# A change to a kernel

A Trainium2 kernel in raw Bass. Each change is traced through the code before it is run; then its result is given, and at the end why.

## The inputs

From the reference program:

~~~python
kernel_name = 'mk_decoder_postln_d1_seqx_r8_4dee4f'
~~~

The reference program's inputs, by name, type and shape:

~~~text
x: float32 [16, 56, 128]
ctx_768: float32 [16, 1500, 96]
L0_attn_in_proj_w: float32 [128, 288]
L0_attn_conv_w: float32 [4, 1, 288]
L0_attn_conv_b: float32 [288]
L0_attn_theta: float32 [1, 1, 32, 4, 4]
L0_attn_decay_slopes: float32 [28]
L0_attn_anchor_slopes: float32 [4]
L0_attn_score_scale: float32 [32]
L0_attn_deriv_logits: float32 [3]
L0_attn_norm_scale: float32 [32]
L0_attn_W_re: float32 [16, 4]
L0_attn_W_im: float32 [16, 4]
L0_attn_out_proj_w: float32 [128, 128]
L0_xattn_Wq: float32 [128, 128]
L0_xattn_bq: float32 [128]
L0_xattn_Wk: float32 [96, 128]
L0_xattn_bk: float32 [128]
L0_xattn_Wv: float32 [96, 128]
L0_xattn_bv: float32 [128]
L0_ffn_Wr: float32 [8, 128]
L0_ffn_br: float32 [8]
L0_ffn_W1: float32 [8, 512, 128]
L0_ffn_b1: float32 [8, 512]
L0_ffn_W2: float32 [8, 128, 512]
L0_ffn_b2: float32 [8, 128]
L0_ffn_gamma: float32 [128]
L0_ffn_beta: float32 [128]
~~~

## The kernel

This version passes the check below. Parts that the changes do not touch are left out, as marked.

~~~python
from contextlib import ExitStack
from math import log, pi, sqrt
import numpy as np
import concourse.bass as bass
from concourse import mybir
ALU = mybir.AluOpType
ACT = mybir.ActivationFunctionType
AX = mybir.AxisListType
F32 = mybir.dt.float32
F16 = mybir.dt.float16
I32 = mybir.dt.int32
U32 = mybir.dt.uint32
B, L, D = 16, 56, 128
K, H, M = 32, 4, 4
TAPS = 4
SK, DC = 1500, 96
E, F = 8, 512
# ... lines 18 to 20 left out
HW = HB * L
PAIRS = B // 2
PT = 2 * L
PPH = PAIRS // HALVES
GAP = 64
GT = GAP + L
KP, KC = 125, 12
KR = 128
SN = 500
SB = SK // SN
FC = F // 128
WS = 16.0
SLOTS = 3
XP = PAIRS - 1
TS = 128
REGION = -(-XP * PT // TS)
EXTRA = (2 * XP * PT - 2) // TS
TILES = E + EXTRA
ROWS = (E * REGION + 1) * TS
ROW = D + 2
PATTERN = 14
NOWHERE = 1 << 20
BK = 128
BIAS_ROWS = 40
# ... lines 45 to 52 stand in the diff
TURN = 6.283185
LN_EPS = 1e-5
V_DOWN = 20
FIRST = [("w_in", 3 * D), ("conv_b", 3), ("theta", M), ("slope", 1), ("dist", L), ("score_scale", 1), ("deriv", 3),
         ("norm_scale", 2 * M), ("w_ri", 2 * M * H), ("group_of", K)]
SMALL = [("group_mask", D), ("ident", D), ("w_out", D), ("w_qT", D),
         ("b_q", 1), ("w_k", DC + 1), ("w_v", D), ("w_r", E), ("b_r", E), ("gamma", D), ("beta", D), ("iota", E),
# ... lines 60 to 62 left out
    at, n = {}, 0
    for name, width in names:
        at[name] = (n, n + width)
# ... lines 66 to 69 left out
        self.eng, self.sem, self.base, self.n = eng, sem, 0, 0
    def turn(self, base):
        self.base, self.n = base, 0
    def mark(self, ins):
        ins.then_inc(self.sem, 1)
        self.n += 1
        return self.base + self.n
    def need(self, value):
        self.eng.wait_ge(self.sem, value)
def decoder_kernel(nc, x_T, x_tok, ctx, ctx_T, first, conv_w, small, half, ones, bias, w_1, w_2, slots, ret, out):
    with ExitStack() as stack:
        def sb(name, shape, dt=F32):
            return stack.enter_context(nc.sbuf_tensor(name, shape, dt))
        def sem(name):
            return stack.enter_context(nc.semaphore(name))
        bank = stack.enter_context(nc.psum_tensor("bank", [128, 8, 512], F32))
# ... lines 86 to 90 left out
        def par(name, rows=128):
# ... lines 92 to 105 left out
        xpad = sb("xpad", [128, B, L + TAPS - 1])
        xtok = sb("xtok", [PT, PAIRS, D])
        x1 = sb("x1", [PT, PAIRS, D])
        rows_late = sb("rows_late", [128, 2 * PAIRS * D])
        x2 = rows_late[0:PT, 0:PAIRS * D].rearrange("p (i d) -> p i d", i=PAIRS)
        x2b = rows_late[0:PT, PAIRS * D:].rearrange("p (i d) -> p i d", i=PAIRS)
        turned_late = sb("turned_late", [128, 2 * T])
        x2T = turned_late[:, 0:2 * PT].rearrange("p (s t) -> p s t", s=2)
        x7 = turned_late[:, 2 * PT:3 * PT].bitcast(F16).rearrange("p (w t) -> p w t", w=2)
# ... lines 115 to 118 left out
        ph_0 = sb("ph_0", [128, M, HW])
# ... lines 120 to 123 left out
        home = sb("home", [128, 2 * work])
        terms, sums = home[:, 0:work], home[:, work:]
        home16 = home[:].bitcast(F16).rearrange("p (e w s n) -> p e w s n", e=E, w=2, s=2)
        poly = [sb("poly_0", [128, HW])[:], y_gated[:, 1, :]]
        ctx_slot = sb("ctx_slot", [KR, SLOTS, 2, KC, DC])
        ctxT_all = sb("ctxT_slot", [128, SLOTS * 2 * SK])
        ctxT_slot = ctxT_all[0:DC + 1].rearrange("p (s j k) -> p s j k", s=SLOTS, j=2)
        w_qk = sb("w_qk", [128, DC + 1])
        qk_all = w_conv[:].rearrange("p g k n -> p (g k n)")[0:DC + 1, 0:T + GAP - L]
        neg_max = sb("neg_max", [128, 1])
        u_sb = sb("u_sb", [GT, DC + 1])
# ... lines 135 to 154 stand in the diff
        at4, n4 = places(HALF)
        half_sb = sb("half_sb", [128, n4], F16)
# ... lines 157 to 159 left out
        rows = mix[0:PT].rearrange("p x c w -> p (x c w)")[:, 0:XP * 2 * ROW].rearrange("p (i w n) -> p i w n", i=XP, w=2)
# ... lines 161 to 249 left out
        a_s, a_max, a_exp, a_t = sem("scores_done"), sem("max_done"), sem("weights_done"), sem("weights_turned")
        a_et2, s_ys = sem("last_turned_read"), sem("y_summed")
        a_et, a_pv, a_u = sem("turned_read"), sem("context_sum_done"), sem("context_sum_read")
        a_ut, a_utsb, a_r = sem("context_sum_turned"), sem("context_sum_turned_read"), sem("values_done")
# ... lines 254 to 259 stand in the diff
        s_half = sem("half_constants_loaded")
        m_wh, m_wl = sem("expert_weights_high"), sem("expert_weights_split")
# ... lines 262 to 266 left out
        r_scat = sem("rows_scattered")
        r_cnt, r_map = sem("expert_counts_done"), sem("tile_map_ready")
        r_chosen = sem("choices_compared")
        m_rw7 = sem("last_pair_weights_ready")
        t_x7h, t_x7 = sem("last_pair_high_ready"), sem("last_pair_split")
# ... lines 272 to 279 left out
        m_x2b = sem("x2_plus_beta_ready")
# ... lines 281 to 287 left out
        Z = {cg: n for n, cg in enumerate(Z_ORDER)}
        Y_BANK, SS_BANK, O_BANK = (6, 7), (7, 6), (3, 7)
        X1_PARTS = (range(0, 1), range(1, PPH), range(PPH, PAIRS))
        T_BANK, QK_BANK = (4, 3, 7), (6, 5, 7)
        SUM_BANK, TURN_BANK = 5, 6
        def pairs_done(n):
            return sum(kind == "pair" for kind, _ in SEQUENCE[:n + 1])
        def tiles_done(n):
# ... lines 296 to 302 stand in the diff
            sp_.dma_start(first_sb[:], first).then_inc(s_in, 16)
            def taps(g):
# ... lines 305 to 307 left out
            def tokens(c):
                sp_.dma_start(xpad[:, c * HB:(c + 1) * HB], x_T[:, c * HB:(c + 1) * HB]).then_inc(s_xT[c], 16)
# ... lines 310 to 315 left out
            sp_.dma_start(ctxT_all[DC:DC + 1], ones).then_inc(s_ones, 16)
            def ctx_pair(i):
                s = i % SLOTS
                for j in range(2):
                    sp_.dma_start(ctxT_slot[0:DC, s, j, :], ctx_T[2 * i + j]).then_inc(s_ctxT[s], 16)
# ... lines 321 to 325 left out
            def load_w(which, e, s):
                src = (w_1, w_2)[which][e]
                sp_.dma_start(w_raw[:, s, which, :], src).then_inc(s_w[RAW * which + s], 16)
# ... lines 329 to 376 left out
        def _(pe):
            def keep_warm(n, to=O_BANK[0]):
                for _ in range(n):
                    mm = pe.matmul(bank[:, to, 0:HW // 2], reset[:, 0:D], reset[:, 0:HW // 2], start=True,
                                   stop=True)
                return mm
# ... lines 383 to 392 left out
            def group_sums(c, n, ks=(0, 1)):
# ... lines 394 to 399 left out
                if ks[-1] == 1:
                    mm.then_inc(s_y, 1)
            def group_squares(c, first, last, done):
# ... lines 403 to 407 left out
                if last == 2 * M:
                    mm.then_inc(s_ss, 1)
            def project_out(c):
# ... lines 411 to 414 left out
                mm.then_inc(s_o, 1)
            def turn_x1(n):
                pe.wait_ge(s_x1, n + 1)
                for j in X1_PARTS[n]:
                    k = j - X1_PARTS[n][0]
                    mm = pe.transpose(bank[:, T_BANK[n], k * PT:(k + 1) * PT], x1[:, j, :], ident[0:PT, 0:PT])
                mm.then_inc(s_x1t, 1)
# ... lines 422 to 426 left out
            def scores(i):
# ... lines 428 to 430 left out
                for n in range(SB):
                    for j, rows in ((0, GAP), (1, L)):
                        at = i * PT + j * L
                        mm = pe.matmul(bank[j * GAP:j * GAP + rows, n, 0:SN], qk_all[:, at:at + rows],
# ... lines 435 to 469 stand in the diff
                pe.wait_ge(a_x2, i + 1)
                pe.wait_ge(a_utsb, i + 1)
                pe.transpose(bank[:, TURN_BANK, 384:384 + PT], x2[:, i, :], ident[0:PT, 0:PT]).then_inc(a_x2t, 1)
            def logits(i):
                pe.wait_ge(a_x2T, i + 2)
                if i >= 2:
                    pe.wait_ge(r_lg, i)
                if i in (2, 4):
                    pe.wait_ge(r_rk, i // 2)
                if i >= 5:
                    pe.wait_ge(r_rk, i - 2)
                pe.matmul(logit_at[i], x2T[:, i % 2, :], par("w_r"), start=True, stop=True).then_inc(r_log, 1)
            def ranks(n):
                pairs = GROUPS[n]
                a, b = pairs[0], pairs[-1] + 1
                def before(j, start=False, stop=False):
                    to = max(a, j + 1)
# ... lines 487 to 494 left out
                mm = pe.matmul(rank_at[n], before16[:], sel[:, a:b, :], start=(a == 0), stop=(b == a + 1))
                for j in range(a, b - 1):
                    mm = before(j, stop=(j == b - 2))
                mm.then_inc(r_rank, 1)
            def totals():
                for j in range(XP):
                    mm = pe.matmul(total_at, ones16[0:PT, 0:32], sel[:, j, :], start=(j == 0), stop=(j == XP - 1))
                mm.then_inc(r_cnt, 1)
            def attend_turn(i):
                pe.wait_ge(a_exp, i + 1)
                scores(i + 1)
                if i >= 2:
                    turn_x2(i - 2)
                if i == 1:
                    pe.wait_ge(s_fold, 1)
                    pe.wait_ge(a_et2, 1)
# ... lines 511 to 520 stand in the diff
                turn_weights(i, 1)
                if i == 2:
                    query_keys(2)
                if i:
                    turn_sum(i - 1)
                turn_weights(i, 2)
                if i == 0:
# ... lines 528 to 565 stand in the diff
            group_sums(0, 0)
            group_sums(0, 1)
            pe.wait_ge(s_xv, 1)
            pe.wait_ge(s_phase, 1)
            keep_warm(4, 0)
# ... lines 571 to 614 left out
            def hidden(n):
# ... lines 616 to 618 left out
                if kind == "pair":
                    pe.wait_ge(t_x7, 1)
# ... lines 621 to 628 left out
                for f in range(FC):
                    to = bank[:, n % 3, f * TS:f * TS + cols]
                    at = slice(f * 128, (f + 1) * 128)
                    pe.matmul(to, b1_hl[:, at], b[:, 0:cols], start=True, stop=False)
                    for m, (part, half) in enumerate(((0, 0), (0, 1), (1, 0))):
                        mm = pe.matmul(to, w[:, 0, part, at], x[:, half, 0:cols], start=False, stop=(m == 2))
                mm.then_inc(t_h, 1)
            def outs(n):
# ... lines 637 to 639 left out
                to = bank[0:cols, 4 + n % 3, 0:D]
# ... lines 641 to 645 left out
                pe.matmul(to, b[:, 0:cols], b2_hl[:], start=True, stop=False)
                for h_, part, done in ((hh, 0, t_hh), (hh, 1, t_hh), (hl, 0, t_hl)):
                    pe.wait_ge(done, n + 1)
                    for f in range(FC):
                        mm = pe.matmul(to, h_[:, n % 3, f, 0:cols], w[:, 1, part, f * D:(f + 1) * D], start=False,
# ... lines 651 to 667 stand in the diff
                return pe.matmul(bank[0:PT, SUM_AT[q], 0:width], ident[0:PT, 0:PT], rows_, start=start, stop=stop)
            pe.wait_ge(t_hl, len(SEQUENCE))
            for q in range(4):
                w = slice(2 * q, min(2 * q + 2, XP))
                summed(q, x2[:, w, :], (w.stop - w.start) * D, start=True)
# ... lines 673 to 676 left out
        def _(act):
# ... lines 678 to 680 left out
            nc.scalar.activation(sp[:, 1:2], sp[:, 0:1], ACT.Exp, scale=-1.0).then_inc(s_sp, 1)
# ... lines 682 to 686 left out
            nc.scalar.activation(time_w[:], par("dist"), ACT.Exp, scale=sp[:, 3:4]).then_inc(s_sp, 1)
# ... lines 688 to 692 left out
            def read_scores(c):
                act.wait_ge(s_z, Z[c, SCORE] + 1)
                act.wait_ge(s_sd, 3)
                nc.scalar.activation(sc[:, c, :], bank[:, Z[c, SCORE], 0:HW], ACT.Identity, bias=sbias[:],
                                     scale=par("score_scale")).then_inc(s_sc, 1)
# ... lines 698 to 735 left out
            def inv_std(own_, var, tmp, to, done):
                a = own_.mark(nc.scalar.activation(tmp, var, ACT.Ln, bias=cst[0:PT, C_EPS:C_EPS + 1]))
                own_.need(a)
                nc.scalar.activation(to, tmp, ACT.Exp, scale=-0.5).then_inc(done, 1)
# ... lines 740 to 743 left out
            def x1T_copy(n):
                act.wait_ge(s_x1t, n + 1)
                a, b = X1_PARTS[n][0] * PT, (X1_PARTS[n][-1] + 1) * PT
                nc.scalar.copy(x1T[:, a:b], bank[:, T_BANK[n], 0:b - a]).then_inc(s_x1T, 1)
            def folded_query_weights():
                act.wait_ge(a_wqk, 1)
                nc.scalar.copy(w_qk[:], bank[:, 7, 0:DC + 1]).then_inc(a_wqksb, 1)
                nc.scalar.activation(qkbias[:], bank[0:DC + 1, 7, 128:129], ACT.Copy, scale=1.0 / sqrt(D)
                                     ).then_inc(a_wqksb, 1)
            def queried_keys(n):
                act.wait_ge(a_qk, n + 1)
                a, b = X1_PARTS[n][0] * PT, (X1_PARTS[n][-1] + 1) * PT
                nc.scalar.activation(qk_all[:, a:b], bank[0:DC + 1, QK_BANK[n], 0:b - a], ACT.Identity,
                                     bias=qkbias[:], scale=1.0 / sqrt(D)).then_inc(a_qksb, 1)
            loop = Own(act, loop_a)
            def weights_exp(i):
                s = i % 2
                act.wait_ge(a_max, i + 1)
                nc.scalar.activation(exp_sb[s].rearrange("q (n k) -> q n k", n=SB), bank[0:GT, 0:SB, 0:SN], ACT.Exp,
# ... lines 763 to 769 stand in the diff
                nc.scalar.copy(uT_sb[:].rearrange("d (j l) -> d j l", j=2),
                               bank[0:DC + 1, TURN_BANK, 256:256 + 2 * GAP]
# ... lines 772 to 778 stand in the diff
                a = own.mark(nc.scalar.activation(tsm[:, 1, w], tsm[:, 0, w], ACT.Exp))
                own.need(a)
                a = own.mark(nc.scalar.activation(tsm[:, 2, w], tsm[:, 1, w], ACT.Ln, bias=cst[0:PT, C_ONE:C_ONE + 1]))
                own.need(a)
                act.wait_ge(r_dest, 1)
                nc.scalar.activation(rows[:, w, 0, D], tsm[:, 2, w], ACT.Exp, scale=-1.0,
                                     bias=cst[0:PT, C_ROUTE:C_ROUTE + 1]).then_inc(r_exp, 1)
# ... lines 786 to 794 stand in the diff
                own.need(a)
                a = own.mark(nc.scalar.activation(tsm[:, 2, XP:], tsm[:, 1, XP:], ACT.Ln,
                                                  bias=cst[0:PT, C_ONE:C_ONE + 1]))
                own.need(a)
                nc.scalar.activation(tsm[:, 3, XP:], tsm[:, 2, XP:], ACT.Exp, scale=-1.0,
                                     bias=cst[0:PT, C_ROUTE:C_ROUTE + 1]).then_inc(r_exp, 1)
            def high_rows(i):
                act.wait_ge(r_dest, 1)
                act.wait_ge(a_x2, i + 1)
                nc.scalar.activation(rows16[:, i, :, 0:D], x2[:, i, :].unsqueeze(1).broadcast_to([PT, 2, D]),
                                     ACT.Copy).then_inc(r_hi, 1)
            def split_high(which, e):
                if e == 0:
# ... lines 808 to 817 stand in the diff
                    weights_exp(i + 1)
                if i == 1:
# ... lines 820 to 831 stand in the diff
                if i == 2:
                    queried_keys(2)
                if i:
# ... lines 835 to 849 stand in the diff
            read_scores(0)
            exponentials(0)
            act.preload_act_table_set("silu_and_others")
# ... lines 853 to 870 left out
            queried_keys(0)
            mix_inv_std(1)
            x1T_copy(1)
# ... lines 874 to 893 stand in the diff
                act.wait_ge(t_h, n + 1)
                if n >= 3:
# ... lines 896 to 898 left out
            def turned_tile(t):
                act.wait_ge(t_T, t + 1)
                act.wait_ge(t_h, at_tile(t - 3) + 1)
                nc.scalar.copy(xT[:, t % 3].rearrange("p w t -> p (w t)"), turn16[t % 2][:, 0:2 * TS]).then_inc(t_xa, 1)
            def weighted(n):
# ... lines 904 to 907 left out
                nc.scalar.activation(out_st[:, t % OB, :], bank[:, 4 + n % 3, 0:D], ACT.Copy,
                                     scale=xs[:, t, D:D + 1]).then_inc(t_os, 1)
            hidden_high(0)
            for n in range(len(SEQUENCE)):
                if HEAD <= n + 2 < HEAD + TILES and SEQUENCE[n + 2][1] >= E:
# ... lines 913 to 921 stand in the diff
                w = slice(2 * q, 2 * q + 2)
                act.wait_ge(f_var2 if second else f_var, q + 1)
                inv_std(own, mv[:, w, 1], lnv[:, w], rstd2[:, w] if second else rstd[:, w],
                        f_rstd2 if second else f_rstd)
            def final_norm(q):
                act.wait_ge(f_bias, q + 1)
                for j in (2 * q, 2 * q + 1):
                    ins = nc.scalar.activation(x1[:, j, :], acc[:, j, :], ACT.Identity, bias=nmr[:, j:j + 1],
                                               scale=rstd2[:, j:j + 1])
# ... lines 931 to 944 left out
        def _(dve):
# ... lines 946 to 1130 left out
            def x2T_copy(i):
                dve.wait_ge(a_x2t, i + 1)
                if i >= 2:
                    dve.wait_ge(r_log, i - 1)
                V.tensor_copy(x2T[:, i % 2, :], bank[:, TURN_BANK, 384:384 + PT]).then_inc(a_x2T, 1)
            def logit_read(a, b):
                dve.wait_ge(r_log, b)
                V.tensor_tensor(logit[:, a:b, :], bank[0:PT, 7, a * E:b * E].rearrange("p (i e) -> p i e", e=E),
                                par("b_r", PT).unsqueeze(1).broadcast_to([PT, b - a, E]), ALU.add).then_inc(r_lg, b - a)
            def top_two(a, b):
                w = slice(a, b)
                dve.wait_ge(r_lg, b)
                for i in range(a, b):
                    V.max(top[:, i, :], logit[:, i, :]).then_inc(r_top, 1)
                dve.wait_ge(r_top, b)
                V.tensor_tensor(tsm[:, 0, w], top[:, w, 1], top[:, w, 0], ALU.subtract).then_inc(r_diff, 1)
                for i in range(a, b):
                    V.max_index(topi[:, i, :], top[:, i, :], logit[:, i, :]).then_inc(r_idx, 1)
# ... lines 1149 to 1200 left out
            def inverse(i):
                s = i % 2
                dve.wait_ge(a_exp, i + 1)
                V.reciprocal(rden[:, s:s + 1], den[:, s:s + 1]).then_inc(a_rden, 1)
            def sum_copy(i):
# ... lines 1206 to 1230 stand in the diff
                    logit_read(0, 2)
                    top_two(0, 2)
                elif i >= 4:
                    logit_read(i - 2, i - 1)
                if i == 5:
                    top_two(2, 4)
                if i in (6, 7):
                    top_two(i - 2, i - 1)
            def compared(i):
                if i in (3, 5):
# ... lines 1241 to 1261 stand in the diff
                    dens.append(denominator(1, scan_weights()))
                    variance(1)
                if i == 2:
                    mixed_norm(2)
# ... lines 1266 to 1281 stand in the diff
                    scan_y(1)
# ... lines 1283 to 1317 stand in the diff
                choose(XP, PAIRS)
                dve.wait_ge(r_chosen, len(GROUPS) + 1)
                dve.wait_ge(r_exp, len(GROUPS) + 1)
                own.mark(V.tensor_scalar(rw7[:, 0, :], chosen[:, XP, 0], tsm[:, 3, XP:], None, ALU.mult))
                m = own.mark(V.tensor_scalar(rw7[:, 1, :], chosen[:, XP, 1], tsm[:, 3, XP:], tsm[:, 1, XP:], ALU.mult,
                                             ALU.mult))
                own.need(m)
                V.tensor_tensor(rw7[:, 2, :], rw7[:, 0, :], rw7[:, 1, :], ALU.add).then_inc(m_rw7, 1)
            def turned_tile(t):
                dve.wait_ge(t_T, t + 1)
                if t >= 3:
                    dve.wait_ge(t_h, at_tile(t - 3) + 1)
                V.tensor_copy(xT[:, t % 3].rearrange("p w t -> p (w t)"), turn16[t % 2][:, 0:2 * TS]).then_inc(t_xv, 1)
            def hidden_low(n):
                kind, k = SEQUENCE[n]
                cols = PT if kind == "pair" else TS
                dve.wait_ge(t_hh, n + 1)
                if n >= 3:
                    dve.wait_ge(t_o, n - 2)
                V.scalar_tensor_tensor(hl[:, n % 3, :, 0:cols], bank[:, n % 3, :].rearrange("p (f t) -> p f t", f=FC)
                                       [:, :, 0:cols], 0.0, hh[:, n % 3, :, 0:cols], ALU.max, ALU.subtract
                                       ).then_inc(t_hl, 1)
# ... lines 1340 to 1346 left out
            def split_low(which, e):
                dve.wait_ge(m_wl, 2 * e + which)
                dve.wait_ge(m_wh, 2 * e + which + 1)
                V.scalar_tensor_tensor(home16[:, e, which, 1, :], w_raw[:, e % RAW, which, :], WS,
                                       home16[:, e, which, 0, :], ALU.mult, ALU.subtract).then_inc(m_wl, 1)
            def pair_out(n):
                e = SEQUENCE[n][1]
                dve.wait_ge(t_o, n + 1)
                if e == 0:
                    dve.wait_ge(m_rw7, 1)
                else:
# ... lines 1358 to 1383 stand in the diff
                if HEAD + E - 3 <= n < HEAD + TILES - 3:
                    staged(n - (HEAD + E - 3))
            def summed_at(j):
                if j == XP:
# ... lines 1388 to 1399 left out
            def last_sum(q):
                dve.wait_ge(m_x2b, PAIRS)
# ... lines 1402 to 1434 left out
        def _(pool):
            G = nc.gpsimd
            G.memset(pattern, 0.0).then_inc(s_pat0, 1)
            pool.wait_ge(s_pat0, 1)
            G.memset(pattern[:, :, D + 1:].bitcast(U32), NOWHERE).then_inc(s_pat, 1)
            G.memset(b1_hl[:], 0.0)
            G.memset(b2_hl[:], 0.0).then_inc(s_bz, 1)
            def low_rows(i):
                pool.wait_ge(r_hi, i + 1)
                G.tensor_tensor(rows16[:, i, :, D:2 * D], x2[:, i, :].unsqueeze(1).broadcast_to([PT, 2, D]),
                                rows16[:, i, :, 0:D], ALU.subtract).then_inc(r_row, 1)
            def plus_beta(i):
                pool.wait_ge(a_x2, i + 1)
                G.tensor_tensor(x2b[:, i, :], x2[:, i, :], par("beta", PT), ALU.add).then_inc(m_x2b, 1)
            def split_low(which, e):
                pool.wait_ge(m_wh, 2 * e + which + 1)
                G.tensor_tensor(home16[:, e, which, 1, :], w_raw[:, e % RAW, which, :], home16[:, e, which, 0, :],
                                ALU.subtract).then_inc(m_wl, 1)
            def second_weights(n):
                w = slice(GROUPS[n][0], GROUPS[n][-1] + 1)
                pool.wait_ge(r_exp, n + 1)
                G.tensor_tensor(rows[:, w, 1, D], rows[:, w, 0, D], tsm[:, 1, w], ALU.mult).then_inc(r_wt, 1)
            def scatter(i, w):
                n = [i in g for g in GROUPS].index(True)
                pool.wait_ge(s_init, 16 * (E * REGION // PATTERN + 1))
                pool.wait_ge(r_row, i + 1)
                pool.wait_ge(r_slot, n + 1)
                pool.wait_ge(r_wt, n + 1)
                G.indirect_dma_start(slots[:], bass.IndirectOffsetOnAxis(ap=slot_i[:, i, w:w + 1], axis=0),
# ... lines 1464 to 1515 stand in the diff
                pool.wait_ge(t_os, t + 1)
                G.indirect_dma_start(ret[:], bass.IndirectOffsetOnAxis(ap=xs_u[:, t, D + 1:D + 2], axis=0),
                                     out_st[:, t % OB, :], None, bounds_check=2 * XP * PT - 1, oob_is_err=False
                                     ).then_inc(t_sc[t % OB], 16)
    return nc
def kernel(x, ctx_768, L0_attn_in_proj_w, L0_attn_conv_w, L0_attn_conv_b, L0_attn_theta, L0_attn_decay_slopes,
# ... lines 1522 to 1529 left out
    def rows(a):
# ... lines 1531 to 1576 left out
    for at in (0, 32):
# ... lines 1578 to 1603 left out
~~~

## The check

Each version is built for the chip and then run in the instruction-level simulator with its race detector on. The run must end, and the outputs must be finite and agree with the reference within bounds. A version can fail by a data race, a semaphore race, a deadlock, NaN or inf, wrong values, a read of memory that it has not written, or a refusal by the build. The simulator fills memory that was never written with NaN and refuses most reads of bytes that still belong to an earlier tile.

## Change 1, to the kernel above

~~~diff
--- before.py
+++ after.py
@@ -45,8 +45,9 @@
 GROUPS = (range(0, 2), range(2, 4), range(4, 5), range(5, 6), range(6, 7))
 OB = 4
 XB = 3
-RAW = 4
-HEAD = 4
+RAW = 5
+HEAD = 5
+POOL_SPLITS = 5
 SEQUENCE = [("pair", e) for e in range(HEAD)] + [("tile", t) for t in range(TILES)] + [("pair", e) for e in
                                                                                       range(HEAD, E)]
 MAGIC = 1.5 * 2.0 ** 23
@@ -135,20 +136,22 @@
         uT_sb = sb("uT_sb", [DC + 1, PT])
         den = sb("den", [GT, 2])
         rden = sb("rden", [GT, 2])
-        res = sb("res", [PT, D])
+        res = sb("res", [PT, 2, D])
         stat = sb("stat", [PT, PAIRS, 6])
         mv = sb("mv", [PT, PAIRS, 2])
         lnv = sb("lnv", [PT, PAIRS])
         rstd = sb("rstd", [PT, PAIRS])
-        attend_rstd = sb("attend_rstd", [PT, 1])
-        attend_lnv = sb("attend_lnv", [PT, 1])
-        attend_mv = sb("attend_mv", [PT, 2])
-        attend_stat = sb("attend_stat", [PT, 6])
+        attend_rstd = sb("attend_rstd", [PT, 2])
+        attend_lnv = sb("attend_lnv", [PT, 2])
+        attend_mv = sb("attend_mv", [PT, 2, 2])
+        attend_stat = sb("attend_stat", [PT, 2, 6])
         exp_sb = [x.rearrange("p m w -> p (m w)")[0:GT, 0:SK]
                   for x in (pc_0[:], convw_sb[:].rearrange("p g k n -> p g (k n)"))]
-        expT_sb = ph_0[0:KP].rearrange("p m w -> p (m w)")[:, 0:KC * GT].rearrange("p (c q) -> p c q", c=KC)
+        expT_sb = [x[0:KP, 0:KC * GT].rearrange("p (c q) -> p c q", c=KC)
+                   for x in [ph_0[:].rearrange("p m w -> p (m w)")] * (PAIRS - 1) + [home[:, (E - 2) * 2 * F:]]]
         w_raw = sb("w_raw", [128, RAW, 2, F])
         pattern = w_raw[:].rearrange("p s w n -> p (s w n)")[:, 0:PATTERN * ROW].rearrange("p (r w) -> p r w", r=PATTERN)
+        idle = xpad[:].rearrange("p b l -> p (b l)")[:, F + D:F + D + 300]
         bias_raw = xpad[:].rearrange("p b l -> p (b l)")[:, 0:F + D]
         b1_hl = sb("b1_hl", [BK, F], F16)
         b2_hl = sb("b2_hl", [BK, D], F16)
@@ -254,6 +257,7 @@
         a_vr, a_rden = sem("values_read_off_psum"), sem("inverse_sum_ready")
         a_res, a_rstd, a_x2 = sem("attended_stats_ready"), sem("attend_rstd_ready"), sem("x2_ready")
         a_x2t, a_x2T = sem("x2_turned"), sem("x2T_ready")
+        s_pause = sem("pause_over")
         s_pat0, s_pat, s_init = sem("pattern_cleared"), sem("empty_slot_pattern_set"), sem("empty_slots_written")
         s_bz, s_bias, s_bhi = sem("expert_bias_cleared"), sem("expert_bias_loaded"), sem("expert_bias_high")
         s_blo = sem("expert_bias_low")
@@ -296,7 +300,8 @@
             return sum(kind == "tile" for kind, _ in SEQUENCE[:n + 1])
         def at_tile(t):
             return SEQUENCE.index(("tile", t))
-        THIRD_BANK = [6] + [3] * (PAIRS - 1)
+        TURNED_BANK = [(3, 4, 6)] + [(3, 4, 3)] * (PAIRS - 2) + [(0, 1, 3)]
+        SUM_BANKS = [SUM_BANK] * (PAIRS - 1) + [2]
         C_EPS, C_HALFPI, C_FACTOR, C_ONE, C_ROUTE = range(5)
         @block.sync
         def _(sp_):
@@ -435,35 +440,38 @@
                                        ctxT_slot[:, s, j, n * SN:(n + 1) * SN], start=True, stop=True)
                 mm.then_inc(a_s, 1)
             def turn_weights(i, third):
-                if third == 2 and THIRD_BANK[i] == 3:
+                to = TURNED_BANK[i][third]
+                if third == 2 and to == TURNED_BANK[i][0]:
                     pe.wait_ge(a_et, 2 * i + 1)
-                to = (3, 4, THIRD_BANK[i])[third]
                 for c in range(4 * third, 4 * third + 4):
                     mm = pe.transpose(bank[0:KP, to, (c % 4) * GT:(c % 4 + 1) * GT],
                                       exp_sb[i % 2][:, c * KP:(c + 1) * KP], ident[0:GT, 0:GT])
                 mm.then_inc(a_t, 1)
-            def context_sum(i):
+            def context_sum(i, chunks=range(KC)):
                 s = i % SLOTS
-                if i:
+                if i < PAIRS - 1 and i:
                     pe.wait_ge(a_vr, i)
                 pe.wait_ge(a_et2, i + 1)
                 pe.wait_ge(a_et, 2 * i + 2)
                 pe.wait_ge(s_ctx[s], 32 * (i // SLOTS + 1))
-                for c in range(KC):
+                for c in chunks:
                     for j, rows in ((0, GAP), (1, L)):
-                        mm = pe.matmul(bank[j * GAP:j * GAP + rows, SUM_BANK, 0:DC],
-                                       expT_sb[:, c, j * GAP:j * GAP + rows], ctx_slot[0:KP, s, j, c, :],
+                        mm = pe.matmul(bank[j * GAP:j * GAP + rows, SUM_BANKS[i], 0:DC],
+                                       expT_sb[i][:, c, j * GAP:j * GAP + rows], ctx_slot[0:KP, s, j, c, :],
                                        start=(c == 0), stop=(c == KC - 1))
-                mm.then_inc(a_pv, 1)
+                if chunks[-1] == KC - 1:
+                    mm.then_inc(a_pv, 1)
             def turn_sum(i):
                 if i == 0:
                     pe.wait_ge(s_v, 2)
                 else:
-                    pe.wait_ge(a_x2T, i + 1)
+                    pe.wait_ge(a_x2T, min(i + 1, PAIRS - 1))
                 pe.wait_ge(a_u, i + 1)
                 pe.transpose(bank[0:DC + 1, TURN_BANK, 256:256 + GT], u_sb[:], ident[0:GT, 0:GT]).then_inc(a_ut, 1)
             def values(i):
                 pe.wait_ge(a_utsb, i + 1)
+                if i == PAIRS - 1:
+                    pe.wait_ge(a_vr, i)
                 pe.matmul(bank[0:PT, SUM_BANK, 128:128 + D], uT_sb[:], par("w_v", DC + 1), start=True,
                           stop=True).then_inc(a_r, 1)
             def turn_x2(i):
@@ -511,10 +519,10 @@
                     group_squares(1, 0, 2, 4)
                     group_squares(1, M, M + 2, 5)
                     group_squares(1, M + 2, 2 * M, 6)
+                if i in (4, 6):
+                    ranks((4, 6).index(i))
                 if i:
                     context_sum(i - 1)
-                if i in (4, 6):
-                    ranks((4, 6).index(i))
                 if i == 2:
                     turn_x1(2)
                 turn_weights(i, 0)
@@ -528,38 +536,35 @@
                     group_sums(1, 1)
                 if i == 1:
                     project_out(1)
+                if i:
+                    values(i - 1)
                 if i == 3:
                     logits(0)
                 if i >= 3:
                     logits(i - 2)
-                if i:
-                    values(i - 1)
             def last_turn():
-                context_sum(PAIRS - 2)
+                p, q = PAIRS - 2, PAIRS - 1
+                pe.wait_ge(a_exp, PAIRS)
+                turn_weights(q, 0)
+                turn_weights(q, 1)
+                context_sum(p)
+                turn_x2(p - 1)
                 ranks(2)
-                turn_x2(PAIRS - 3)
-                pe.wait_ge(a_exp, PAIRS)
-                turn_weights(PAIRS - 1, 0)
-                turn_weights(PAIRS - 1, 1)
-                turn_sum(PAIRS - 2)
-                logits(PAIRS - 3)
-                turn_weights(PAIRS - 1, 2)
-                values(PAIRS - 2)
-                keep_warm(1, 0)
-                context_sum(PAIRS - 1)
+                turn_weights(q, 2)
+                context_sum(q, range(0, KC // 2))
+                turn_sum(p)
+                logits(p - 1)
+                context_sum(q, range(KC // 2, KC))
+                values(p)
+                turn_sum(q)
                 ranks(3)
-                turn_x2(PAIRS - 2)
-                keep_warm(2, 0)
-                logits(PAIRS - 2)
-                turn_sum(PAIRS - 1)
-                keep_warm(1, 0)
-                values(PAIRS - 1)
-                ranks(4)
-                totals()
-                keep_warm(4, 0)
-                turn_x2(PAIRS - 1)
-                keep_warm(1, 0)
-                logits(PAIRS - 1)
+                values(q)
+                keep_warm(1, 4)
+                turn_x2(p)
+                keep_warm(1, 4)
+                logits(p)
+                turn_x2(q)
+                keep_warm(1, 4)
             pe.wait_ge(s_par, 16)
             pe.matmul(bank[:, 7, 0:DC + 1], par("w_qT"), par("w_k"), start=True, stop=True)
             pe.matmul(bank[0:DC + 1, 7, 128:129], par("w_k"), par("b_q"), start=True, stop=True).then_inc(a_wqk, 1)
@@ -651,17 +656,17 @@
                                        stop=(h_ is hl and f == FC - 1))
                 mm.then_inc(t_o, 1)
             pe.wait_ge(s_half, 16)
-            pe.wait_ge(s_blo, 1)
-            keep_warm(1, 0)
+            pe.wait_ge(s_blo, 2)
             hidden(0)
+            ranks(4)
+            totals()
             for n in range(len(SEQUENCE)):
-                if n == HEAD - 1:
-                    turn_tile(0)
-                    turn_tile(1)
-                elif HEAD <= n < HEAD + TILES - 2:
+                if HEAD - 2 <= n < HEAD + TILES - 2:
                     turn_tile(n + 2 - HEAD)
                 if n + 1 < len(SEQUENCE):
                     hidden(n + 1)
+                if n == 0:
+                    logits(PAIRS - 1)
                 outs(n)
             SUM_AT = (3, 7, 0, 1)
             def summed(q, rows_, width, start=False, stop=False):
@@ -763,7 +768,7 @@
                                      bias=neg_max[0:GT, :], accum_out=den[:, s:s + 1]).then_inc(a_exp, 1)
             def turned_copy(i):
                 act.wait_ge(a_t, 3 * i + 3)
-                nc.scalar.copy(expT_sb[:, 8:12, :], bank[0:KP, THIRD_BANK[i], 0:4 * GT]
+                nc.scalar.copy(expT_sb[i][:, 8:12, :], bank[0:KP, TURNED_BANK[i][2], 0:4 * GT]
                                .rearrange("p (c q) -> p c q", c=4)).then_inc(a_et2, 1)
             def turned_sum(i):
                 act.wait_ge(a_ut, i + 1)
@@ -772,7 +777,8 @@
                                .rearrange("d (j l) -> d j l", j=2)[:, :, 0:L]).then_inc(a_utsb, 1)
             def attended_inv_std(i):
                 act.wait_ge(a_res, i + 1)
-                inv_std(loop, attend_mv[:, 1:2], attend_lnv[:], attend_rstd[:], a_rstd)
+                s = i % 2
+                inv_std(loop, attend_mv[:, s, 1:2], attend_lnv[:, s:s + 1], attend_rstd[:, s:s + 1], a_rstd)
             def route_weights(n):
                 w = slice(GROUPS[n][0], GROUPS[n][-1] + 1)
                 act.wait_ge(r_diff, n + 1)
@@ -786,9 +792,11 @@
             def bias_high():
                 act.wait_ge(s_bias, 16)
                 act.wait_ge(s_bz, 1)
+                a = own.mark(nc.scalar.activation(bias_raw[0:BIAS_ROWS, F:], bias_raw[0:BIAS_ROWS, F:], ACT.Copy,
+                                                  scale=WS))
                 nc.scalar.activation(b1_hl[0:BIAS_ROWS], bias_raw[0:BIAS_ROWS, 0:F], ACT.Copy)
-                nc.scalar.activation(b2_hl[0:BIAS_ROWS], bias_raw[0:BIAS_ROWS, F:], ACT.Copy, scale=WS
-                                     ).then_inc(s_bhi, 1)
+                own.need(a)
+                nc.scalar.activation(b2_hl[0:BIAS_ROWS], bias_raw[0:BIAS_ROWS, F:], ACT.Copy).then_inc(s_bhi, 1)
             def last_weights():
                 act.wait_ge(r_diff, PAIRS - 2)
                 a = own.mark(nc.scalar.activation(tsm[:, 1, XP:], tsm[:, 0, XP:], ACT.Exp))
@@ -808,10 +816,10 @@
                     act.wait_ge(s_v, 2)
                 act.wait_ge(s_w[RAW * which + e % RAW], 16 * (e // RAW + 1))
                 raw = w_raw[:, e % RAW, which, :]
-                if e < 6:
+                if e < POOL_SPLITS:
                     a = own.mark(nc.scalar.activation(raw, raw, ACT.Copy, scale=WS))
                     own.need(a)
-                nc.scalar.activation(home16[:, e, which, 0, :], raw, ACT.Copy, scale=1.0 if e < 6 else WS
+                nc.scalar.activation(home16[:, e, which, 0, :], raw, ACT.Copy, scale=1.0 if e < POOL_SPLITS else WS
                                      ).then_inc(m_wh, 1)
             def attend_turn(i):
                 if i + 1 < PAIRS:
@@ -820,12 +828,9 @@
                     factor(1)
                 if i == 2:
                     x1T_copy(2)
-                if i == PAIRS - 1:
-                    high_rows(i - 2)
-                if i and i != PAIRS - 2:
+                if i:
                     turned_sum(i - 1)
-                if i != PAIRS - 2:
-                    turned_copy(i)
+                turned_copy(i)
                 if i == 0:
                     square(1, M, M + 2)
                     square(1, M + 2, 2 * M)
@@ -835,15 +840,22 @@
                     if i == 1:
                         mix_inv_std(2)
                     attended_inv_std(i - 1)
+                if i == 1:
+                    split_high(0, 0)
+                if i == 2:
+                    split_high(1, 0)
+                    split_high(0, 1)
+                    split_high(1, 1)
                 if i == 3:
                     high_rows(0)
-                if 3 <= i < PAIRS - 1:
+                if i >= 3:
                     high_rows(i - 2)
-                    split_high(0, i - 3)
-                    split_high(1, i - 3)
-                if i in (3, 5, 6):
-                    route_weights((3, 5, 6).index(i))
-                if i == 4:
+                if 3 <= i < 6:
+                    split_high(0, i - 1)
+                    split_high(1, i - 1)
+                if i in (3, 5):
+                    route_weights((3, 5).index(i))
+                if i == 6:
                     bias_high()
             read_values(0)
             angles(0)
@@ -874,20 +886,20 @@
             weights_exp(0)
             queried_keys(1)
             square(1, 0, M)
-            for i in range(PAIRS):
+            for i in range(PAIRS - 1):
                 attend_turn(i)
+            route_weights(2)
+            high_rows(PAIRS - 3)
+            turned_copy(PAIRS - 1)
+            turned_sum(PAIRS - 2)
             route_weights(3)
-            split_high(0, 4)
-            split_high(1, 4)
+            turned_sum(PAIRS - 1)
+            attended_inv_std(PAIRS - 2)
+            attended_inv_std(PAIRS - 1)
             high_rows(PAIRS - 2)
-            turned_sum(PAIRS - 1)
-            attended_inv_std(PAIRS - 1)
+            act.wait_ge(a_x2t, PAIRS)
+            nc.scalar.copy(x7[:, 0, :], bank[:, TURN_BANK, 384:384 + PT]).then_inc(t_x7h, 1)
             route_weights(4)
-            act.wait_ge(a_x2T, PAIRS + 1)
-            nc.scalar.copy(x7[:, 0, :], x2T[:, XP % 2, :]).then_inc(t_x7h, 1)
-            split_high(0, 5)
-            split_high(1, 5)
-            last_weights()
             def hidden_high(n):
                 kind, k = SEQUENCE[n]
                 cols = PT if kind == "pair" else TS
@@ -913,9 +925,10 @@
                     turned_tile(SEQUENCE[n + 2][1])
                 if n + 1 < len(SEQUENCE):
                     hidden_high(n + 1)
-                if n in (0, 1):
-                    split_high(0, 6 + n)
-                    split_high(1, 6 + n)
+                if n == 0:
+                    last_weights()
+                if 1 <= n < 7:
+                    split_high((n + 1) % 2, POOL_SPLITS + (n - 1) // 2)
                 if SEQUENCE[n][0] == "tile":
                     weighted(n)
             def final_inv_std(q, second):
@@ -1206,25 +1219,26 @@
                 s = i % 2
                 dve.wait_ge(a_rden, i + 1)
                 dve.wait_ge(a_pv, i + 1)
-                V.tensor_scalar(u_sb[:, 0:DC], bank[0:GT, SUM_BANK, 0:DC], rden[:, s:s + 1], None,
+                V.tensor_scalar(u_sb[:, 0:DC], bank[0:GT, SUM_BANKS[i], 0:DC], rden[:, s:s + 1], None,
                                 ALU.mult).then_inc(a_u, 1)
             def turned_copy(i):
                 for n in (0, 1):
                     dve.wait_ge(a_t, 3 * i + n + 1)
-                    V.tensor_copy(expT_sb[:, 4 * n:4 * n + 4, :], bank[0:KP, 3 + n, 0:4 * GT]
+                    V.tensor_copy(expT_sb[i][:, 4 * n:4 * n + 4, :], bank[0:KP, TURNED_BANK[i][n], 0:4 * GT]
                                   .rearrange("p (c q) -> p c q", c=4)).then_inc(a_et, 1)
-            def attended(i, between=None):
+            def attended_stats(i):
+                s = i % 2
                 dve.wait_ge(a_r, i + 1)
-                V.tensor_tensor(res[:], bank[0:PT, SUM_BANK, 128:128 + D], x1[:, i, :], ALU.add).then_inc(a_vr, 1)
+                V.tensor_tensor(res[:, s], bank[0:PT, SUM_BANK, 128:128 + D], x1[:, i, :], ALU.add).then_inc(a_vr, 1)
                 dve.wait_ge(a_vr, i + 1)
-                a = loop.mark(V.bn_stats(attend_stat[:], res[:]))
+                a = loop.mark(V.bn_stats(attend_stat[:, s], res[:, s]))
                 loop.need(a)
                 V.tensor_copy(carrier[:, 0:1], cst[:, 0:1])
-                V.bn_aggr(attend_mv[:], attend_stat[:]).then_inc(a_res, 1)
-                if between:
-                    between()
+                V.bn_aggr(attend_mv[:, s], attend_stat[:, s]).then_inc(a_res, 1)
+            def attended_norm(i):
+                s = i % 2
                 dve.wait_ge(a_rstd, i + 1)
-                V.tensor_scalar(x2[:, i, :], res[:], attend_mv[:, 0:1], attend_rstd[:], ALU.subtract,
+                V.tensor_scalar(x2[:, i, :], res[:, s], attend_mv[:, s, 0:1], attend_rstd[:, s:s + 1], ALU.subtract,
                                 ALU.mult).then_inc(a_x2, 1)
             def routed(i):
                 if i == 3:
@@ -1241,21 +1255,6 @@
                     select((i - 3) // 2)
                 if i == 6:
                     select(2)
-            def turned_sum(i):
-                dve.wait_ge(a_ut, i + 1)
-                V.tensor_copy(uT_sb[:].rearrange("d (j l) -> d j l", j=2),
-                              bank[0:DC + 1, TURN_BANK, 256:256 + 2 * GAP]
-                              .rearrange("d (j l) -> d j l", j=2)[:, :, 0:L]).then_inc(a_utsb, 1)
-            def last_third(i):
-                dve.wait_ge(a_t, 3 * i + 3)
-                V.tensor_copy(expT_sb[:, 8:12, :], bank[0:KP, THIRD_BANK[i], 0:4 * GT]
-                              .rearrange("p (c q) -> p c q", c=4)).then_inc(a_et2, 1)
-            def bias_low():
-                low = slice(32, BIAS_ROWS)
-                dve.wait_ge(s_bhi, 1)
-                V.tensor_tensor(b1_hl[low], bias_raw[low, 0:F], b1_hl[low], ALU.subtract)
-                V.scalar_tensor_tensor(b2_hl[low], bias_raw[low, F:], WS, b2_hl[low], ALU.mult, ALU.subtract
-                                       ).then_inc(s_blo, 1)
             def attend_turn(i):
                 maximum(i + 1)
                 if i == 1:
@@ -1266,16 +1265,13 @@
                 inverse(i)
                 if i >= 2:
                     x2T_copy(i - 2)
+                if i in (4, 6):
+                    place((4, 6).index(i))
                 if i:
                     sum_copy(i - 1)
                 if i == 1:
                     gated(1)
                 turned_copy(i)
-                if i == PAIRS - 2:
-                    turned_sum(i - 1)
-                    last_third(i)
-                if i in (4, 6):
-                    place((4, 6).index(i))
                 if i == 0:
                     scan_im(1, 0)
                     scan_im(1, 1)
@@ -1283,35 +1279,40 @@
                 if i == 1:
                     mixed_stats(2, mixed(1))
                 if i:
-                    attended(i - 1, between=lambda: routed(i))
+                    attended_stats(i - 1)
+                    routed(i)
+                    attended_norm(i - 1)
                 compared(i)
             def last_turn():
-                inverse(PAIRS - 1)
-                sum_copy(PAIRS - 2)
-                x2T_copy(PAIRS - 3)
-                turned_copy(PAIRS - 1)
+                p, q = PAIRS - 2, PAIRS - 1
+                inverse(q)
+                turned_copy(q)
+                sum_copy(p)
+                x2T_copy(p - 1)
                 place(2)
-                logit_read(PAIRS - 3, PAIRS - 2)
-                attended(PAIRS - 2, between=lambda: top_two(PAIRS - 3, PAIRS - 2))
+                logit_read(p - 1, p)
+                top_two(p - 1, p)
                 select(3)
-                bias_low()
-                sum_copy(PAIRS - 1)
-                x2T_copy(PAIRS - 2)
+                sum_copy(q)
+                attended_stats(p)
                 place(3)
-                logit_read(PAIRS - 2, PAIRS - 1)
-                top_two(PAIRS - 2, PAIRS - 1)
+                attended_norm(p)
+                attended_stats(q)
+                x2T_copy(p)
+                logit_read(p, q)
+                attended_norm(q)
+                top_two(p, q)
+                dve.wait_ge(t_x7h, 1)
+                V.tensor_tensor(x7[:, 1, :], bank[:, TURN_BANK, 384:384 + PT], x7[:, 0, :], ALU.subtract).then_inc(t_x7, 1)
+                x2T_copy(q)
                 select(4)
-                attended(PAIRS - 1, between=lambda: place(4))
-                x2T_copy(PAIRS - 1)
-                dve.wait_ge(t_x7h, 1)
-                V.tensor_tensor(x7[:, 1, :], x2T[:, XP % 2, :], x7[:, 0, :], ALU.subtract).then_inc(t_x7, 1)
+                place(4)
             maximum(0)
             scan_re(1, 0)
             scan_re(1, 1)
             for i in range(PAIRS - 1):
                 attend_turn(i)
             last_turn()
-            tile_map()
             def last_route():
                 logit_read(XP, PAIRS)
                 top_two(XP, PAIRS)
@@ -1358,26 +1359,25 @@
                     dve.wait_ge(t_acc, e)
                 V.scalar_tensor_tensor(acc[:, XP, :], bank[0:PT, 4 + n % 3, 0:D], rw7[:, 2, e:e + 1],
                                        acc[:, XP, :] if e else x2[:, XP, :], ALU.mult, ALU.add).then_inc(t_acc, 1)
+            hidden_low(0)
             last_route()
-            hidden_low(0)
             expert = []
             def expert_of_extra(k):
                 if k == 0:
                     dve.wait_ge(r_map, 1)
                 expert.append(dve.value_load(map_e[0:1, k:k + 1], min_val=0, max_val=E - 1))
             for n in range(len(SEQUENCE)):
-                if n == HEAD - 1:
-                    turned_tile(0)
-                    turned_tile(1)
-                elif HEAD <= n < HEAD + E - 2:
+                if HEAD - 2 <= n < HEAD + E - 2:
                     turned_tile(n + 2 - HEAD)
                 if n + 1 < len(SEQUENCE):
                     hidden_low(n + 1)
                 if SEQUENCE[n][0] == "pair":
                     pair_out(n)
-                if 2 <= n < 6:
-                    split_low(n % 2, 5 + n // 2)
-                for k in range(2 * n, 2 * n + 2) if n < 2 else range(n + 2, n + 3) if n + 2 < EXTRA else ():
+                if n == 0:
+                    tile_map()
+                if 4 <= n < 10:
+                    split_low(n % 2, POOL_SPLITS + (n - 4) // 2)
+                for k in range(n - 1, n) if 1 <= n <= EXTRA else ():
                     expert_of_extra(k)
                 if n == HEAD + E - 3:
                     dve.wait_ge(m_wl, 2 * E)
@@ -1464,52 +1464,66 @@
                                      rows[:, i, w, :], None).then_inc(r_scat, 16)
             pool.wait_ge(s_sq, 4)
             G.tensor_tensor(sums[:, 0:2 * HW], sums[:, 0:2 * HW], sums[:, 2 * HW:4 * HW], ALU.add).then_inc(s_fold, 1)
+            def bias_low():
+                low = slice(32, BIAS_ROWS)
+                pool.wait_ge(s_bhi, 1)
+                pool.wait_ge(m_x2b, PAIRS - 3)
+                G.tensor_tensor(b1_hl[low], bias_raw[low, 0:F], b1_hl[low], ALU.subtract).then_inc(s_blo, 1)
+                pool.wait_ge(s_blo, 1)
+                G.tensor_tensor(b2_hl[low], bias_raw[low, F:], b2_hl[low], ALU.subtract).then_inc(s_blo, 1)
+                pool.wait_ge(s_blo, 2)
+            def pause():
+                G.memset(idle, 0.0).then_inc(s_pause, 1)
             pool.wait_ge(s_o, 2)
             G.tensor_copy(rows_u[:, :, :, D + 1], par("dest", PT).rearrange("p (i w) -> p i w", i=XP)).then_inc(r_dest, 1)
+            pool.wait_ge(a_max, 5)
+            split_low(0, 0)
+            split_low(1, 0)
+            split_low(0, 1)
+            split_low(1, 1)
             low_rows(0)
             low_rows(1)
-            split_low(0, 0)
-            split_low(1, 0)
             second_weights(0)
             plus_beta(0)
             plus_beta(1)
+            split_low(0, 2)
+            scatter(0, 0)
+            split_low(1, 2)
+            scatter(0, 1)
             low_rows(2)
-            scatter(0, 0)
-            split_low(0, 1)
-            scatter(0, 1)
-            split_low(1, 1)
             scatter(1, 0)
             plus_beta(2)
+            split_low(0, 3)
+            scatter(1, 1)
+            split_low(1, 3)
             low_rows(3)
-            scatter(1, 1)
-            split_low(0, 2)
-            split_low(1, 2)
             second_weights(1)
             plus_beta(3)
+            split_low(0, 4)
+            split_low(1, 4)
             low_rows(4)
             scatter(2, 0)
-            split_low(0, 3)
+            plus_beta(4)
             scatter(2, 1)
-            split_low(1, 3)
+            bias_low()
             scatter(3, 0)
+            low_rows(5)
+            scatter(3, 1)
             second_weights(2)
-            plus_beta(4)
-            scatter(3, 1)
-            low_rows(5)
+            pause()
             scatter(4, 0)
+            pause()
+            scatter(4, 1)
             second_weights(3)
-            split_low(0, 4)
-            scatter(4, 1)
-            split_low(1, 4)
+            pause()
             scatter(5, 0)
             low_rows(6)
             scatter(5, 1)
             second_weights(4)
+            pause()
             scatter(6, 0)
+            pause()
             scatter(6, 1)
-            pool.wait_ge(m_rw7, 1)
-            split_low(0, 5)
-            split_low(1, 5)
             for i in range(PAIRS - 3, PAIRS):
                 plus_beta(i)
             for t in range(TILES):
~~~

### Trace

1. The diff, hunk by hunk.
 - RAW and HEAD go from 4 to 5, and POOL_SPLITS=5 is new.
 - `res` and `attend_*` get two slots. `expT_sb` becomes a list whose pair 7 lives in `home`. `idle` is a view of `xpad`.
 - Semaphore `s_pause` is new. TURNED_BANK and SUM_BANKS replace THIRD_BANK.
 - PE: `context_sum` is split into chunks, `ranks` and `values` move earlier, `last_turn` is reordered, and `ranks(4)`, `totals`, `logits(7)` move after `hidden(0)`.
 - ACT: the weight splits of experts 0 to 4 run earlier, bias scaling is in place, the tail is reordered, and x7 is read from PSUM bank 6.
 - DVE: `attended` is split in two, `last_turn` is reordered, and `tile_map` and `split_low` run later.
 - Pool: `bias_low`, `pause` and a new order.

2. Views. `home16` fixes `home` at 8*2*2*512 halves, which is 8192 fp32 columns. Pair 7's `expT` starts at (8-2)*1024 = 6144 and uses 12*120 = 1440 of 2048 columns, so it fits. This is the space of experts 6 and 7. `split_high` first touches expert 6 at n=3, after ACT waits on `t_h` from `hidden` matmuls that follow `context_sum(7)` on PE. The older `sums` readers end before `s_v` reaches 2. `idle` is columns 640 to 940 of 16*59 = 944, disjoint from `bias_raw` (0 to 640). `w_raw` grows by 4096 bytes and `res` by 512; the total cannot be formed from the printed lines.

3. Weight splits. ACT order is (0,0) in turn 1; (1,0),(0,1),(1,1) in turn 2; experts 2, 3, 4 in turns 3 to 5; then n=1..6 gives (0,5),(1,5),(0,6),(1,6),(0,7),(1,7). This is the `m_wh` order 2e+which+1. Pool does ten low splits, experts 0 to 4. DVE at n=4..9 does the other six, each behind `m_wl >= 2e+which`, so 16 is reached before the wait at n=10. Experts below 5 are scaled in place and Pool subtracts plainly; from 5 up ACT and DVE both apply WS. Is (0,0) in ACT turn 1 too early? It waits `s_v` 2, which `variance(1)` in DVE turn 1 should supply, and neither needs ACT beyond that point. The loader is left out.

4. Pair 7's banks. `pe.wait_ge(a_exp, PAIRS)` orders the exponent read of banks 0 to 2 before `turn_weights(7,0)` and `(7,1)` write banks 0 and 1. Third 2 goes to bank 3, whose pair-6 read is covered by `context_sum(6)` waiting `a_et2 >= 7`. Since 3 differs from TURNED_BANK[7][0]=0, the skipped wait is not needed. The sum goes to bank 2. `sum_copy(7)` reads it after `a_pv` 8, incremented only by chunk 11. `hidden(0)`, `(1)`, `(2)` reuse banks 0, 1, 2 after PE waited `a_et` 16 and, in `turn_sum(7)`, `a_u` 8.

5. Bank 6. `turn_sum(6)` waits `a_x2T >= 7`; given `logits(i)` waits i+2, the count runs one ahead, so 7 means copies 0 to 5 are done. `turn_sum(7)` uses 7 as well, with `min(8,7)`: can it overwrite `turn_x2(6)`? No, that transpose is issued later. Its predecessor's ACT read is closed by `values(6)` waiting `a_utsb` 7. `turn_x2(6)` follows `values(7)`, which waited `a_utsb` 8. `turn_x2(7)` follows `logits(6)`, which waited `a_x2T` 8. ACT then reads bank 6 into x7 after `a_x2t` 8, DVE waits `t_x7h` before its read, and `x2T_copy(7)` follows on DVE. The two readers never overlap.

6. Bank 5. `values(7)` newly waits `a_vr >= 7`, the read of `values(6)`. `context_sum(7)` no longer uses the bank, so its dropped wait costs nothing. `u_sb` is rewritten by `sum_copy(7)` after `a_pv` 8, and `turn_sum(6)` precedes that matmul on PE; the Trainium skill's page on TensorE states that matmuls complete in program order.

7. Tail deadlock, run as a cycle search.
 - DVE `turned_copy(7)` needs only PE's first two transposes. `sum_copy(6)` needs `context_sum(6)`. `x2T_copy(5)` needs `turn_x2(5)`. `place(2)` needs `ranks(2)`. All are issued on PE before `turn_sum(6)`.
 - `logits(5)` needs `r_lg` 5 (2+1+1+1) and `r_rk` 3, both already produced. ACT `route_weights(3)` needs `r_diff` 4 from `top_two(5,6)`.
 - `turn_sum(7)` needs `sum_copy(7)`, after `select(3)`. ACT `turned_sum(7)` follows, then `attended_inv_std(6)` and `(7)`. DVE waits `a_rstd` 7 and 8 in the same order.
 - `hidden(0)` needs `s_blo` 2 and x7. `place(4)` needs `ranks(4)`, right after `hidden(0)`, which does not need `hidden_low(0)`. `logits(7)` needs `r_rk` 5 and `a_x2T` 9, both then present. `last_route` and ACT `last_weights` meet at `r_diff` 6 and `r_exp` 6. No cycle appears.

8. Earlier turns. In turn 4, PE issues `ranks(0)` before `context_sum(3)`, and DVE does `place(0)` before `sum_copy(3)`, matching orders. `values` before `logits` matches `attended_stats` before `routed`. `res[:, s]` separates pair 7's statistics from pair 6's normalisation.

9. Bias. ACT scales `bias_raw[.., F:]` in place and waits `own.need(a)` before the copy. Pool waits `s_bhi`, and its own `m_x2b >= 5` is met by `plus_beta(0..4)` issued before it. PE now waits `s_blo` 2. Mixed fp32 and fp16 operands on Pool already occur in `split_low`.

10. `pause` memsets `idle` five times. Is the first ordered against the second? `scatter(4,0)` between them waits `r_wt` 3, incremented before the first pause, so no semaphore orders them. Both write zeros on one engine, each core to its own partitions, and the Trainium skill's GPSIMD page puts the stale hazard on reads of partitions another core wrote. Nothing reads `idle` later. Earlier `xpad` readers precede `s_bhi`. Whether the detector objects to such repeated writes is unsettled by the printed lines.

11. `tile_map` now runs after `pair_out(0)`, while PE has issued `hidden(1)` and `outs(0)` and may go on. The bank of `total_at` is left out. Bank 3 would be safe until `turn_tile(0)` at n=3, which follows `outs(2)` and hence `hidden_low(2)`, issued after `tile_map`. `expert_of_extra` covers k=0..11 at n=1..12, and `staged(k)` comes at n=k+10, later.

12. Weighing. The riskiest new access is PE's reuse of banks 0 to 3 for pair 7, closed by the `a_exp` 8, `a_et` 16, `a_et2` 7 and 8, and `a_u` 8 waits. What remains is possible but unproven: the repeated `idle` writes and the unseen bank of `total_at`, both of which would show as a data race. The forecast is a pass.

Verdict before the run: it passes the check (chance of passing: 66 in 100).

### Result

The version failed with a data race.

~~~text
RaceCondition: Serialization hazard (Pool instruction with Q7 core 2 reading SBUF partitions 32-47 then Pool instruction with Q7 core 0 reading SBUF partitions 32-47): the earlier instruction completes at semaphore $210 >= 96 and engine Pool has only waited for $210 >= 0 when the current instruction issues; two Q7 cores both reading, or both writing, the same 16 SBUF partitions at the same time can corrupt data and hang the Pool engine (seen on trn2 hardware). Make the Pool engine wait for the earlier instruction's completion before it issues the current one.
Earlier instruction:
I-3893 :  PL DMACopy out=[dt.float32@slots_set:[[130, 7296], [1, 130]]] in=[dt.float32@mix_set+650:[[2688, 112], [1, 130]], dt.int32@slot_i_set+5:[[14, 112], [1, 1]], R[Pool_last_index_3891]] queue=qPoolDynamic mode=Copy oob_is_err=True cce_op=AluOpType.bypass single_packet=False ant_dge_precooked=False  update:S[rows_scattered]+=16
Current instruction:
I-3896 :  PL TensorTensor wait:S[x2_plus_beta_ready]>=5 out=[dt.float16@b1_hl_set+16384:[[512, 8], [1, 512]]] in=[dt.float32@xpad_set+30208:[[944, 8], [1, 512]], dt.float16@b1_hl_set+16384:[[512, 8], [1, 512]]] op=AluOpType.subtract  update:S[expert_bias_low]++1
~~~

## Trying a fix

The earlier instruction is `scatter(2, 1)`: `slot_i_set+5` is column 2*2+1, and it is the sixth scatter, so `r_scat` reaches 6*16 = 96. Its 112 partitions start at 0, so core 2 reads 32-47. The current instruction is the first subtract of `bias_low`. Its operands start at partition 32 (`low = slice(32, BIAS_ROWS)`), so core 0 reads that group. Change 1 moved this work from DVE to Pool and put `bias_low()` right after that scatter. `m_x2b >= 5` closes Pool's compute instructions only, up to `plus_beta(4)`, and Pool never waits on `r_scat`. A repair by a wait at this place must cover all six scatters. That also covers `scatter(2, 0)`; the closing `s_blo` 2 wait already guards `scatter(3, 0)`. The other printed Pool compute operands start at partition 0. Waiting inside `bias_low` keeps the work on Pool.

~~~diff
--- before.py
+++ after.py
@@ -1469,4 +1469,5 @@
                 pool.wait_ge(s_bhi, 1)
                 pool.wait_ge(m_x2b, PAIRS - 3)
+                pool.wait_ge(r_scat, 16 * 6)
                 G.tensor_tensor(b1_hl[low], bias_raw[low, 0:F], b1_hl[low], ALU.subtract).then_inc(s_blo, 1)
                 pool.wait_ge(s_blo, 1)
~~~

Six scatters of 16 precede `bias_low()`, so the count 96 is reachable and needs every one of them complete. The seventh is issued after the wait, so no uncounted increment races it. The scatters wait for nothing that `bias_low` produces, so no cycle arises. No space is added. The first fault may hide another: the repeated `pause` writes to `idle` have no wait between them, and the bank of `total_at` is not printed. Those two hold the chance down. Chance of passing: 66 in 100.

The patched version failed with a data race.

~~~text
RaceCondition: Single-core race (core 0)
WRITE(xpad) without proper synchronization with prior op WRITE(xpad) which is Pool instruction #46, but this WRITE is only synchronized with Pool instructions through #45.
Prior Instruction I-3919 :  PL Memset out=[dt.float32@xpad_set+640:[[944, 128], [1, 300]]] mode=Const constant=0  update:S[pause_over]++1
Current Instruction I-3927 :  PL Memset out=[dt.float32@xpad_set+640:[[944, 128], [1, 300]]] mode=Const constant=0  update:S[pause_over]++1
~~~

### A second try, on top of the first

The run shows that the first fault is gone and that another, which it hid, now shows. Both memsets cover the same 300 columns of `xpad` from 640, which is `idle`, so they are two calls of `pause`. The earlier one is Pool instruction #46, and Pool has synchronised only through #45. Step 10 gives the order: `second_weights(2)`, `pause()`, `scatter(4, 0)`, `pause()`. The scatter waits for `r_wt` 3, which `second_weights(2)` raises before the first pause, likely #45. Change 1 increments `s_pause` in `pause`, but no printed line waits for it. The later three calls have the same gap: `scatter(5, 0)` waits only for `second_weights(3)`, issued before the third pause. Each call must wait for the count of calls before it. A counter inside `pause` mends all five.

~~~diff
--- before.py
+++ after.py
@@ -1474,6 +1474,10 @@
                 G.tensor_tensor(b2_hl[low], bias_raw[low, F:], b2_hl[low], ALU.subtract).then_inc(s_blo, 1)
                 pool.wait_ge(s_blo, 2)
+            paused = []
             def pause():
+                if paused:
+                    pool.wait_ge(s_pause, len(paused))
                 G.memset(idle, 0.0).then_inc(s_pause, 1)
+                paused.append(1)
             pool.wait_ge(s_o, 2)
             G.tensor_copy(rows_u[:, :, :, D + 1], par("dest", PT).rearrange("p (i w) -> p i w", i=XP)).then_inc(r_dest, 1)
~~~

The five memsets raise `s_pause` to 1 through 5, and calls two to five wait for 1 through 4. Each counted increment is issued earlier on Pool and each later one comes after the wait, so the count is reachable, unraced and free of a cycle. No space is added. The run had stopped in Pool's tail, so what follows is untested: `tile_map` on the unprinted bank of `total_at`, the later splits and the routed tiles. Chance of passing: 72 in 100.

The patched version passed the check.

The pass confirms the waits on `r_scat` and `s_pause` together; the patched version was not run on a chip. Both faults are cured with real order. Given up: Pool stands until six scatters have landed, and each pause after the first starts only when its predecessor is complete. `scatter(5, 0)` "waits only for `second_weights(3)`" is false: it also waits on `s_init`, `r_row` and `r_slot`, none closing the third pause.

## Why change 1 failed

Pool cores count from the operand's start partition, and two of them must not both read, or both write, the same 16 partitions at the same time; the rule is the message's. Before the change the low half ran on DVE, so no second Pool core was involved. A chip would be exposed too: the message records the hazard on trn2 hardware. The second rule is the detector's: overlapping writes on Pool need a completion wait or an explicit drain between them, even for equal values.

The trace in hindsight. Step 9 went wrong: "Pool waits `s_bhi`, and its own `m_x2b >= 5` is met by `plus_beta(0..4)`". It checked that the waits could be met, not which earlier Pool instructions they complete, nor that `low` starts at partition 32. The printed neighbour was `scatter(2, 1)`, immediately before `bias_low()`.

Step 10 argued from "each core to its own partitions" and from the stale hazard on reads of another core's writes. The first holds for `idle`, whose view covers all partitions from 0, but not between operands that start at 0 and operands that start at 32, as in `bias_low`. The second is true of stale reads but is not the only hazard: the first message also bars two cores both reading, or both writing, the same 16 partitions at the same time.

Step 10 did find the second fault, that "no semaphore orders" the first two pauses, but left open whether the detector objects. It does. A printed line pointed that way: Pool waits for `s_pat0` between its two overlapping memsets of `pattern`. Steps 10 and 12 should have weighed this against a pass. Step 12 was also wrong in its list of what remains, which left out the reads of `bias_low`, and in its forecast of a pass. The doubt about the bank of `total_at` drew no report: the patched version passed with those lines untouched.

To carry over. When a compute instruction moves to Pool and its operands start at another partition than those of earlier Pool instructions, work out which Q7 core serves each 16 partitions. Require that a wait or an explicit drain covers the completion of every earlier Pool instruction, scatters included, that read those partitions through another core where this one reads them, or wrote them where this one writes. Ask for a completion wait or an explicit drain between overlapping Pool writes as well, even when they write the same value.
